# A change to a kernel

A Trainium2 kernel in raw Bass. Each change is traced through the code before it is run; then its result is given, and at the end why.

## The inputs

The reference program's inputs, by name, type and shape:

~~~text
x: float32 [32, 32, 128]
cond_64: float32 [32, 64]
fside_16xSxS_0: float32 [16, 32, 32]
mask_BxS_bk0: bool [32, 32]
mask_BxS_bf1: bool [32, 32]
L0_cond_wt: float32 [8, 128]
L0_cond_wg: float32 [8, 64]
L0_cond_w_gate: float32 [8, 128, 64]
L0_cond_w_up: float32 [8, 128, 64]
L0_cond_w_down: float32 [8, 64, 128]
L0_cond_sw_gate: float32 [128, 128]
L0_cond_sw_up: float32 [128, 128]
L0_cond_sw_down: float32 [128, 128]
L0_ffn_w_gate: float32 [128, 8]
L0_ffn_b_gate: float32 [8]
L0_ffn_W1: float32 [8, 128, 512]
L0_ffn_b1: float32 [8, 512]
L0_ffn_W2: float32 [8, 512, 128]
L0_ffn_b2: float32 [8, 128]
L1_cond_g_in: float32 [128]
L1_cond_null_attn_bias: float32 [16]
L1_cond_Wq: float32 [128, 1024]
L1_cond_Wkv: float32 [128, 128]
L1_cond_Wo: float32 [1024, 128]
L1_cond_g_out: float32 [128]
L1_ffn_gate_w: float32 [8, 128]
L1_ffn_w1: float32 [512, 8, 128]
L1_ffn_b1: float32 [8, 512]
L1_ffn_w2: float32 [128, 8, 512]
L1_ffn_b2: float32 [8, 128]
L2_cond_g_norm: float32 [128]
L2_cond_Wq: float32 [128, 1024]
L2_cond_Wkv: float32 [128, 128]
L2_cond_q_scale: float32 [64]
L2_cond_k_scale: float32 [64]
L2_cond_null_attn_bias: float32 [16]
L2_cond_w0: float32 [1, 128]
L2_cond_b0: float32 [128]
L2_cond_g0: float32 [128]
L2_cond_w1: float32 [128, 128]
L2_cond_b1: float32 [128]
L2_cond_g1: float32 [128]
L2_cond_w2: float32 [128, 16]
L2_cond_b2: float32 [16]
L2_cond_Wout: float32 [1024, 128]
L2_cond_g_out: float32 [128]
L2_ffn_ln1_w: float32 [128]
L2_ffn_ln1_b: float32 [128]
L2_ffn_ln2_w: float32 [128]
L2_ffn_ln2_b: float32 [128]
L2_ffn_w_qkv: float32 [128, 384]
L2_ffn_b_qkv: float32 [384]
L2_ffn_w_o: float32 [128, 128]
L2_ffn_b_o: float32 [128]
L2_ffn_w_gate: float32 [128, 8]
L2_ffn_w1: float32 [8, 128, 512]
L2_ffn_b1: float32 [8, 512]
L2_ffn_w2: float32 [8, 512, 128]
L2_ffn_b2: float32 [8, 128]
L3_cond_wt: float32 [8, 128]
L3_cond_wg: float32 [8, 64]
L3_cond_w_gate: float32 [8, 128, 64]
L3_cond_w_up: float32 [8, 128, 64]
L3_cond_w_down: float32 [8, 64, 128]
L3_cond_sw_gate: float32 [128, 128]
L3_cond_sw_up: float32 [128, 128]
L3_cond_sw_down: float32 [128, 128]
L3_ffn_router_w: float32 [8, 128]
L3_ffn_gate_w: float32 [8, 128, 256]
L3_ffn_gate_b: float32 [8, 256]
L3_ffn_up_w: float32 [8, 128, 256]
L3_ffn_up_b: float32 [8, 256]
L3_ffn_down_w: float32 [8, 256, 128]
L3_ffn_down_b: float32 [8, 128]
~~~

## The kernel

This version passes the check below. Parts that the changes do not touch are left out, as marked.

~~~python
from contextlib import ExitStack
import numpy as np
import concourse.bass as bass
from concourse import mybir
ALU = mybir.AluOpType
ACT = mybir.ActivationFunctionType
F32 = mybir.dt.float32
F16 = mybir.dt.float16
U8 = mybir.dt.uint8
U32 = mybir.dt.uint32
AX_X = mybir.AxisListType.X
P = 128
BATCH = 32
SEQ = 32
TOK = BATCH * SEQ
TILES = TOK // P
HALF = 512
EXPERTS = 8
WSCALE = 64.0
MASKED = -1.0e30
KEYS = SEQ + 1
# ... lines 22 to 36 left out
STAGES = ["cond0", "ffn0", "res0", "pre1", "att1", "post1", "ffn1", "res1", "pre2", "att2", "post2",
          "ln1", "self2", "ln2", "ffn2", "res2", "cond3", "ffn3", "res3"]
def expert_cols(kind):
    c = kind["chunks"]
    n_up = 2 if kind["gated"] else 1
    weights = n_up * c * P + c * P
# ... lines 43 to 48 stand in the diff
    for name, n in [
        ("ident", P), ("iota", 8), ("eps", 1), ("headmask", 4), ("ones_pair", 2), ("ones_block", P), ("causal", 4 * KEYS),
        ("posm", 1),
# ... lines 52 to 62 left out
ROWS = {}
def _row_layout():
    at = 0
# ... lines 66 to 69 left out
N_ROWS = _row_layout()
N_ATT = TOK + P + 64 + 8 * P
# ... lines 72 to 74 left out
class Chain:
    def __init__(self, eng, sem):
        self.eng, self.sem, self.n = eng, sem, 0
# ... lines 78 to 80 left out
    def wait(self):
        self.eng.wait_ge(self.sem, self.n)
    def step(self, ins):
# ... lines 84 to 89 stand in the diff
    if kind["gated"]:
        return [(0, 0, "down", 0), (1, 1, "up", 0), (4, 1, "down", 0), (5, 0, "up", 1)]
    return [(2, 1, "up", 0), (5, 1, "down", 0), (10, 0, "up", 1), (13, 0, "down", 1)]
# ... lines 93 to 99 left out
    up = (2 if kind["gated"] else 1) * kind["chunks"] * P
# ... lines 101 to 103 left out
        return dict(mask=0, weights=0, copy=1, transpose=2, spread=3, pieces=4)
    return dict(mask=0, weights=1, copy=4, transpose=4, spread=6, pieces=2)
def ffn_steps(st):
    return 2 * COND_CHUNKS if st[:4] == "cond" else 2 * EXPERTS * FFN_KINDS[int(st[3])]["chunks"]
def family(st):
    return "moe" if st[:4] == "cond" or st[:3] == "ffn" else "att" if st[:3] == "att" else \
        "self" if st[:4] == "self" else "norm"
def signals_of(st):
    if family(st) == "moe":
        cond = st[:4] == "cond"
# ... lines 114 to 125 stand in the diff
        return dict(q=16, q_sb=16, k=2, kk=1, v=1, v_sb=1, sc=8, biased=16, rowmax=8, sub=8, ex=8, rsum=8, p=16,
                    pt=8, pt_sb=8, pv=16, o=32, wo=2, zeroed=1, bm=16, sq=1, ssq=1, k_sb=1, q2=16, ss=4, rq=2)
# ... lines 128 to 134 stand in the diff
    def __getitem__(self, name):
        return self.sems[name]
    def at(self, name, n):
        return self.sems[name], n + self.before[name]
def build_program(nc, dram, out, stages=None):
    stages = STAGES if stages is None else stages
    with ExitStack() as ctx:
        def sb(name, shape, dt=F32):
            return ctx.enter_context(nc.sbuf_tensor(name, shape, dt))
# ... lines 144 to 146 left out
        rows = sb("rows", [P, N_ROWS])
# ... lines 148 to 157 left out
        STAGE_COLS = 1032
        w_stage = sb("w_stage", [P, 2 * STAGE_COLS])
        w_hi = sb("w_hi", [P, 2 * 1024], F16)
        w_lo = sb("w_lo", [P, 2 * 1024], F16)
        w_bias = sb("w_bias", [P, 2 * 12])
        RING = 4
# ... lines 164 to 168 left out
        wtd = gate_wtd[:, 2 * HALF:4 * HALF].rearrange("p (r n) -> p r n", r=2)
# ... lines 170 to 173 left out
        oT = sb("oT", [P, 16 * 512])
# ... lines 175 to 177 left out
        brow = sb("brow", [P, 2, 4, KEYS])
        att_w = sb("att_w", [P, N_ATT])
        self_w = sb("self_w", [P, N_SELF])
        p_sb, pT = h32[:, 0:2, :], h32[:, 2:4, :]
        s_sb = gate_wtd[:, 0:3 * 16 * KEYS].rearrange("p (r n) -> p r n", r=3)
        tok = sb("tok", [P, TILES, P])
        st6 = sb("st6", [P, TILES, 6])
        mv = sb("mv", [P, TILES, 2])
# ... lines 186 to 191 stand in the diff
        w16 = kbd[:, 768:832].bitcast(F16).rearrange("p (t e) -> p t e", t=TILES)
        wT16 = kbd[0:16, 832:832 + TOK // 2].bitcast(F16)
        rel = tok
        relT = oT[0:16, 0:TOK]
        psum = ctx.enter_context(nc.psum_tensor("psum", [P, 8, HALF], F32))
        def sm(name, lo=0, n=None, p=P):
            at, width = SMALL[name]
            n = width - lo if n is None else n
            return small[0:p, at + lo:at + lo + n]
        def rw(name, p=P):
            at, width = ROWS[name]
            return rows[0:p, at:at + width]
        ident = sm("ident")
        relb_dram = nc.dram_tensor("relb_scratch", [16, SEQ * SEQ], F32)
        c_small, c_rows, c_sel, c_x, c_attw1, c_attw2, c_selfw, c_mask, c_brow, c_relw, c_relr, c_nb = (
            sem(n) for n in ("c_small", "c_rows", "c_sel", "c_x", "c_attw1", "c_attw2", "c_selfw", "c_mask", "c_brow",
                             "c_relw", "c_relr", "c_nb"))
        out_done = sem("out_done")
        S, shared, count = {}, {}, {}
        for st in stages:
# ... lines 212 to 224 left out
        rel_s = {n: sem(f"rel_{n}") for n in ("h0", "t0", "t0s", "m1", "h1", "t1", "t1s", "m2", "sb", "sq", "si")}
        use_rel = "att2" in stages
        prev = {}
        before = None
        for st in stages:
# ... lines 230 to 232 left out
        for st in stages:
# ... lines 234 to 245 left out
        def ready(eng, st):
            if prev[st] is None:
                eng.wait_ge(c_x, 16)
            else:
                eng.wait_ge(S[prev[st]]["out"], OUTS[prev[st]])
        SRC, DST = {}, {}
        at = resid
        for st in stages:
# ... lines 254 to 269 left out
        def free_staging(eng, st, slot):
            users = weight_users()
            k = users.index(st)
            if k:
                u = users[k - 1]
# ... lines 275 to 297 stand in the diff
                for slot in range(2):
                    free_staging(sp, st, slot)
                    sp.dma_start(w_stage[:, slot * STAGE_COLS:slot * STAGE_COLS + cols],
                                 src[slot]).then_inc(s[f"w_dma{slot}"], 16)
# ... lines 302 to 311 left out
        def _(pool):
# ... lines 313 to 315 left out
                    pool.sem_inc(shared["moe"][n], AHEAD)
# ... lines 317 to 387 left out
            def ffn(st):
# ... lines 389 to 402 left out
                    pool.tensor_tensor(a, a, wtd[:, half, :], ALU.add).then_inc(s["acc"], 1)
# ... lines 404 to 420 left out
                for k in range(per, per + WEIGH):
                    if weighed_at(kind, k) is not None:
# ... lines 423 to 431 stand in the diff
                    pool.wait_ge(*s.at("prod", k + 1))
                    pool.wait_ge(*s.at("spread_sb", 2 * (chunk - 1) + half + 1))
                    h = h32[:, k % RING, :]
                    pool.tensor_tensor(h, h, wide[:, chunk - 1, half * HALF:(half + 1) * HALF], ALU.mult)\
                        .then_inc(s["weighed"], 1)
# ... lines 437 to 452 left out
        def _(pe):
            mm = pe.matmul
            def mm3(out, w, x, start, stop):
                mm(out, w[0], x[0], start=start, stop=False)
                mm(out, w[0], x[1], start=False, stop=False)
                return mm(out, w[1], x[0], start=False, stop=stop)
# ... lines 459 to 480 left out
            def spread(st, first, n):
                s = S[st]
                off = EXPERTS if st[:4] == "cond" else 0
                if first == 0:
                    pe.wait_ge(*s.at("wTsb", 1))
                for k in range(first, first + n):
                    e, half = k // 2, k % 2
                    if k >= 2:
                        pe.wait_ge(*s.at("spread_sb", k - 1))
                    mm(psum[:, 6 + k % 2, :], sel16[:, (off + e) * P:(off + e + 1) * P],
                       wT16[:, half * HALF:(half + 1) * HALF], start=True, stop=True).then_inc(s["spread"], 1)
            def ffn(st):
# ... lines 493 to 498 left out
                def up(i, k):
# ... lines 500 to 503 left out
                    if gated:
                        pe.wait_ge(*s.at("prod", per * i + k - 1))
                        banks = [2 * (k % 2), 2 * (k % 2) + 1]
                    else:
                        pe.wait_ge(*s.at("act", per * i + k - 3))
# ... lines 509 to 516 stand in the diff
                        pe.wait_ge(*s.at(f"w_split{slot}", 2 * i + 2))
                    pe.wait_ge(*s.at("hid", per * i + j + 1))
                    if c == 0:
                        pe.wait_ge(*s.at("wtd", 4 * i + j // C - 1))
                    w0 = slot * 1024 + (n_up * C + c) * P
# ... lines 522 to 542 left out
                for j in range(per - LAG, per):
                    down(EXPERTS // 2 - 1, j)
            def cond(st):
                s = S[st]
# ... lines 547 to 553 stand in the diff
                            pe.wait_ge(*s.at("prod", k - 1))
# ... lines 555 to 568 stand in the diff
                        mm3(psum[:, 4 + half, :], (w_hi[:, w0:w0 + P], w_lo[:, w0:w0 + P]),
                            (h_hi[:, j % RING, :], h_lo[:, j % RING, :]), chunk == 0, chunk == COND_CHUNKS - 1)\
                            .then_inc(s["down"], 1)
            def layer_norm(st):
                s = S[st]
# ... lines 574 to 582 stand in the diff
            def attention(st):
                s = S[st]
                layer = int(st[3])
                src = SRC[st]
# ... lines 587 to 645 left out
                def contexts(t):
# ... lines 647 to 649 left out
                    for bp in range(2):
# ... lines 651 to 656 stand in the diff
                    query_norms(2, 8, 8)
                    query_norms(3, 0, 16)
                for t in range(TILES + 1):
                    if t + 2 < TILES:
                        scores(t + 2)
                    if t < TILES:
# ... lines 663 to 675 stand in the diff
# ... lines 676 to 738 left out
            def relative_bias():
                pe.wait_ge(rel_s["h0"], 1)
                pe.transpose(psum[:, 0, 0:63], rel[0:63, 0, :], sm("ident", 0, 63, 63)).then_inc(rel_s["t0"], 1)
                pe.wait_ge(rel_s["t0s"], 1)
                mm(psum[0:63, 1, 0:P], rel[:, 1, 0:63], sm("relw1"), start=True, stop=True).then_inc(rel_s["m1"], 1)
                pe.wait_ge(rel_s["h1"], 1)
                pe.transpose(psum[:, 2, 0:63], rel[0:63, 2, :], sm("ident", 0, 63, 63)).then_inc(rel_s["t1"], 1)
                pe.wait_ge(rel_s["t1s"], 1)
                for part in range(2):
                    for i in range(16):
                        q = 16 * part + i
                        last = mm(psum[0:16, 3 + part, i * SEQ:(i + 1) * SEQ], sm("relw2"),
                                  rel[:, 3, 31 - q:63 - q], start=True, stop=True)
                last.then_inc(rel_s["m2"], 1)
# ... lines 753 to 774 left out
        def _(dve):
# ... lines 776 to 822 left out
            def ffn(st):
# ... lines 824 to 830 left out
                def hidden(i, k):
                    r = k % RING
                    dve.wait_ge(*s.at("act", per * i + k + 1))
                    dve.wait_ge(*s.at("down", per * i + k - RING + 1))
                    chain.step(dve.tensor_copy(h_hi[:, r, :], h32[:, r, :]))
                    tt(h_lo[:, r, :], h32[:, r, :], h_hi[:, r, :], ALU.subtract).then_inc(s["hid"], 1)
# ... lines 837 to 842 stand in the diff
                        ALU.add, ALU.mult).then_inc(s["prod"], 1)
# ... lines 844 to 855 left out
                def step(i, k, first=False):
                    if gated:
                        product(i, k)
                        if not first or k:
                            low_of_product(i, k - 1)
                    else:
                        hidden(i, k)
                    if first and k == at["mask"]:
                        router_mask(st)
                    if first and k == at["weights"]:
                        router_weights(st)
                    if first and k == at["copy"]:
                        router_copy(st)
                    y = weighed_at(kind, k)
                    if y is not None:
                        if first:
                            dve.wait_ge(*s.at("spread_sb", y + 1))
                        weigh(i, y)
                    y = weighed_at(kind, per + k)
                    if y is not None and not first:
                        weigh(i - 1, y)
# ... lines 877 to 887 left out
                if gated:
                    low_of_product(EXPERTS // 2 - 1, per - 1)
                for k in range(per, per + WEIGH):
                    if weighed_at(kind, k) is not None:
# ... lines 892 to 902 stand in the diff
                        r = k % RING
                        dve.wait_ge(*s.at("act", k + 1))
                        if k >= RING:
# ... lines 906 to 911 stand in the diff
                        router_mask(st)
                        router_weights(st)
                    if k == 2:
                        router_copy(st)
                    if k >= 2:
                        r = (k - 2) % RING
                        dve.wait_ge(*s.at("high", k - 1))
# ... lines 919 to 926 stand in the diff
                    last = dve.bn_aggr(mv[:, t, :], st6[:, t, :])
                    chain.done(last)
                chain.wait()
# ... lines 930 to 938 stand in the diff
                kv = kbd[:, :].rearrange("p (b q k) -> p b q k", q=2, k=KEYS)
                nk = sm("nk1")
# ... lines 941 to 980 left out
                def query_scales(half):
                    dve.wait_ge(*s.at("rq", half + 1))
                    r = rq[:, :].rearrange("p (g h x) -> p g h x", g=2, h=2)[:, :, half, :]
                    chain.step(ts(r, r, 1e-12, None, ALU.max))
# ... lines 985 to 991 stand in the diff
# ... lines 992 to 995 left out
                        for g2 in range(2):
# ... lines 997 to 999 left out
                            if layer == 2:
# ... lines 1001 to 1004 left out
                                src = sl
                            tt(sl, src, table, ALU.add).then_inc(s["biased"], 1)
# ... lines 1007 to 1021 stand in the diff
# ... lines 1022 to 1041 left out
                for t in range(-1, TILES + 1):
# ... lines 1043 to 1060 left out
                    if t >= 1:
# ... lines 1062 to 1068 left out
                        dve.sem_inc(s["c"], 1)
                x = keep[:, :].rearrange("p (t b i) -> p t b i", b=4, i=SEQ)
                for b in range(4):
# ... lines 1072 to 1103 stand in the diff
                if st[:3] == "res":
                    add = SRC[st]
                    if st == "res2":
# ... lines 1107 to 1113 stand in the diff
                    attention(st)
# ... lines 1115 to 1118 left out
        @block.scalar
# ... lines 1120 to 1127 stand in the diff
                s = S[st]
                scale = 1.0 if st[:4] == "cond" else 1.0 / WSCALE
                for k in range(first, first + n):
                    act.wait_ge(*s.at("spread", k + 1))
                    fn(big[:, k * HALF:(k + 1) * HALF], psum[:, 6 + k % 2, :], ACT.Copy, scale=scale)\
                        .then_inc(s["spread_sb"], 1)
# ... lines 1134 to 1138 left out
                    act.wait_ge(*S[u].at("down", ffn_steps(u)))
                    if u[:3] == "ffn":
                        act.wait_ge(*S[u].at("wtd", 2 * EXPERTS))
            def high_half(st, slot, part, i):
                s = S[st]
                kind = FFN_KINDS[int(st[3])]
                n, cols = expert_cols(kind)
                base, bias = slot * STAGE_COLS, slot * 12
                lo, hi = part_cols(kind, part)
                if part == "up":
                    act.wait_ge(*s.at(f"w_dma{slot}", 16 * (i + 1)))
                    if kind["gated"]:
                        c = kind["chunks"]
                        chain.done(fn(w_bias[:, bias + 1:bias + 1 + c], w_stage[:, base + n + 1:base + n + 1 + c],
                                      ACT.Copy, scale=WSCALE))
                        chain.done(fn(w_bias[:, bias + 1 + c:bias + 1 + 2 * c],
                                      w_stage[:, base + n + 1 + c:base + n + 1 + 2 * c], ACT.Copy))
                    else:
                        chain.done(fn(w_bias[:, bias + 1:bias + cols - n], w_stage[:, base + n + 1:base + cols],
                                      ACT.Copy))
                else:
                    chain.done(fn(w_bias[:, bias:bias + 1], w_stage[:, base + n:base + n + 1], ACT.Copy, scale=WSCALE))
                chain.step(fn(w_stage[:, base + lo:base + hi], w_stage[:, base + lo:base + hi], ACT.Copy, scale=WSCALE))
                fn(w_hi[:, slot * 1024 + lo:slot * 1024 + hi], w_stage[:, base + lo:base + hi], ACT.Copy)\
                    .then_inc(s[f"w_hi{slot}"], 1)
            def ffn(st):
# ... lines 1165 to 1185 left out
                def pair(i, first=False, last=False):
                    done = 0
                    for k in range(per):
# ... lines 1189 to 1195 stand in the diff
                            dst, bank = gate32[:, k % 2, :], 2 * (k % 2)
                        else:
                            act.wait_ge(*s.at("hid", per * i + k - RING + 1))
                            dst, bank = h32[:, k % RING, :], k % 4
# ... lines 1200 to 1218 left out
            def cond(st):
                s = S[st]
# ... lines 1221 to 1233 stand in the diff
                            act.wait_ge(*s.at("prod", j + 1))
# ... lines 1235 to 1239 left out
                for half in range(2):
                    act.wait_ge(*s.at("down", 2 * COND_CHUNKS - 1 + half))
                    fn(DST[st][:, half * HALF:(half + 1) * HALF], psum[:, 4 + half, :], ACT.Copy,
# ... lines 1243 to 1255 stand in the diff
                q = big[:, :].rearrange("p (g b h i) -> p g h b i", g=2, h=4, i=SEQ)
# ... lines 1257 to 1261 left out
                for k, (half, g2, h4) in enumerate(Q_ORDER):
# ... lines 1263 to 1266 left out
                    if layer == 2 and k == 6:
# ... lines 1268 to 1272 left out
                        act.sem_inc(s["k_sb"], 1)
# ... lines 1274 to 1279 stand in the diff
                        e = s_sb[:, (t + 1) % 3, :]
                        fn(e, e, ACT.Exp).then_inc(s["ex"], 1)
                    if 0 <= t < TILES:
                        act.wait_ge(*s.at("pt", t + 1))
                        if t >= 2:
                            act.wait_ge(*s.at("pv", 2 * t - 2))
                        fn(pT[:, t % 2, :], psum[:, 6 + t % 2, :], ACT.Copy).then_inc(s["pt_sb"], 1)
                    if t >= 1:
# ... lines 1288 to 1294 stand in the diff
                                    .then_inc(s["o"], 1)
                for half in range(2):
                    act.wait_ge(*s.at("wo", half + 1))
# ... lines 1298 to 1301 left out
            def self_attention(st):
# ... lines 1303 to 1306 left out
                for half in range(2):
                    for g in range(4):
                        r = slice(32 * g, 32 * g + 32)
                        chain.done(fn(km[r, g, half * HALF:(half + 1) * HALF], psum[r, 2 + half, :], ACT.Identity,
# ... lines 1311 to 1316 stand in the diff
                        e = s_sb[:, (t + 1) % 3, 0:512]
                        fn(e, e, ACT.Exp, scale=float(8.0 ** -0.5)).then_inc(s["ex"], 1)
                    if 0 <= t < TILES:
                        act.wait_ge(*s.at("pt", t + 1))
                        if t >= 2:
                            act.wait_ge(*s.at("pv", t - 1))
                        fn(pT[:, t % 2, :], psum[:, 2 + t % 2, :], ACT.Copy).then_inc(s["pt_sb"], 1)
                    if t >= 2:
# ... lines 1325 to 1368 stand in the diff
                elif st[:3] == "ffn":
# ... lines 1370 to 1405 left out
    cond = a("cond_64")
# ... lines 1407 to 1429 left out
    for name, (at, n) in SMALL.items():
# ... lines 1431 to 1433 left out
    rows = np.concatenate([r[n] for n in ROWS]).reshape(1, N_ROWS)
# ... lines 1435 to 1443 left out
    brow = np.zeros((4, SEQ, 2, 4, KEYS), f)
# ... lines 1445 to 1470 left out
    for layer, wo in ((1, "Wo"), (2, "Wout")):
# ... lines 1472 to 1476 left out
    wo = a("L2_ffn_w_o").reshape(4, 4, 8, P).transpose(0, 2, 1, 3).reshape(32, 4 * P)
    d["self_w"] = np.concatenate([a("L2_ffn_w_qkv"), np.concatenate([wo] * 4)], axis=1)
    return {k: np.ascontiguousarray(v) for k, v in d.items()}
def make(nc, arrays, stages=None):
    dram = {}
    for name, v in arrays.items():
        dram[name] = nc.dram_tensor(f"in_{name}", v.shape, mybir.dt.from_np(v.dtype), kind="ExternalInput").ap()
# ... lines 1484 to 1493 left out
~~~

## The check

Each version is built for the chip and then run in the instruction-level simulator with its race detector on. The run must end, and the outputs must be finite and agree with the reference within bounds. A version can fail by a data race, a semaphore race, a deadlock, NaN or inf, wrong values, a read of memory that it has not written, or a refusal by the build. The simulator fills memory that was never written with NaN and refuses most reads of bytes that still belong to an earlier tile.

## Change 1, to the kernel above

~~~diff
--- before.py
+++ after.py
@@ -43,6 +43,8 @@
     return weights, weights + 1 + n_up * c
 COND_CHUNKS = 5
 COND_COLS = COND_CHUNKS * 3 * P
+COND_PARTS = [(0, 2 * 3 * P), (2 * 3 * P, COND_COLS)]
+COND_SPREAD = {3: (0, 3), 4: (3, 3), 5: (6, 2)}
 SMALL = {}
 def _small_layout():
     at = 0
@@ -84,6 +86,7 @@
         self.done(ins)
         self.wait()
 AHEAD, AHEAD_OF = 4, ("wtd", "acc", "up", "act", "hid", "down", "prod", "high")
+COND_LAG = 4
 LAG = 3
 WEIGH = 4
 def splits(kind):
@@ -114,12 +117,12 @@
         gated = FFN_KINDS[int(st[3])]["gated"] if st[:3] == "ffn" else False
         steps, n = ffn_steps(st), 1 if cond else EXPERTS // 2
         wide = 8 if cond else 2 * EXPERTS
-        second, splits0 = (0, 1) if cond else (n, 2 * n)
+        second = 0 if cond else n
         outs = 0 if cond else 2 * EXPERTS
         return dict(logits=1, lg_sb=1, ex=1, w16=1, wT=1, wTsb=1, spread=wide, spread_sb=wide, split=1,
-                    w_dma0=16 * n, w_dma1=16 * second, w_hi0=splits0, w_hi1=2 * second, w_split0=splits0,
+                    w_dma0=16 * n, w_dma1=16 * second, w_hi0=2 * n, w_hi1=2 * second, w_split0=2 * n,
                     w_split1=2 * second,
-                    up=steps, act=steps, hid=steps, down=steps, wtd=outs, acc=outs,
+                    gate=steps if cond or gated else 0, up=steps, act=steps, hid=steps, down=steps, wtd=outs, acc=outs,
                     rep=1 if cond else 0, weighed=steps - 2 if cond else 0,
                     prod=steps if cond or gated else 0, high=steps if cond or gated else 0)
     if family(st) == "att":
@@ -128,7 +131,7 @@
     if family(st) == "self":
         return dict(zeroed=1, qkv=5, q_sb=1, k_sb=1, v_sb=1, sc=8, sub=8, ex=8, rsum=8, p=8, pt=8, pt_sb=8, pv=8, c=8,
                     ct=8, ct_sb=8, wo=4)
-    return dict(tr=1, stats=1, sq=1, norm=8, back=2)
+    return dict(tr=2, stats=1, sq=1, inv=1, norm=4, norm_act=4, back=2)
 class Signals:
     def __init__(self, sems, before, out):
         self.sems, self.before = dict(sems, out=out), dict(before, out=0)
@@ -186,6 +189,8 @@
         rstd = sb("rstd", [P, TILES])
         sq8 = sb("sq8", [P, TILES])
         rq = sb("rq", [P, BATCH * 4])
+        table_probe = sb("table_probe", [P, 1])
+        nmr = sb("nmr", [P, TILES])
         red = sb("red", [P, 2, 2, 16])
         rt = kbd[:, 0:768].rearrange("p (k n) -> p k n", n=64)
         rt_idx = sb("rt_idx", [P, 64], U32)
@@ -275,23 +280,40 @@
                 if u[:3] == "ffn":
                     eng.wait_ge(*S[u].at(f"w_split{slot}", EXPERTS))
                 else:
-                    eng.wait_ge(*S[u].at("w_split0", 1))
+                    eng.wait_ge(*S[u].at("w_split0", 2))
         @block.sync
         def _(sp):
+            def load_conditioner(st):
+                for slot in range(2):
+                    free_staging(sp, st, slot)
+                sp.dma_start(w_stage[:, 0:COND_COLS], dram[f"{st}_w"]).then_inc(S[st]["w_dma0"], 16)
             sp.dma_start(small[:, :], dram["small"]).then_inc(c_small, 16)
+            sp.dma_start(rows[:, :], dram["rows"].broadcast_to([P, N_ROWS])).then_inc(c_rows, 16)
             sp.dma_start(resid[:, :], dram["xT"]).then_inc(c_x, 16)
+            if stages[0][:4] == "cond":
+                load_conditioner(stages[0])
             sp.dma_start(sel16[:, :], dram["sel16"]).then_inc(c_sel, 16)
             sp.dma_start(ident16[:, :], dram["ident16"]).then_inc(c_sel, 16)
-            sp.dma_start(rows[:, :], dram["rows"].broadcast_to([P, N_ROWS])).then_inc(c_rows, 16)
             sp.dma_start(brow[:, :, :, :].rearrange("p l g k -> p (l g k)"), dram["brow"]).then_inc(c_brow, 16)
             sp.dma_start(mask_u8[:, :], dram["mask"].broadcast_to([P, 2 * TOK])).then_inc(c_mask, 16)
             sp.dma_start(self_w[:, :], dram["self_w"]).then_inc(c_selfw, 16)
+            first_att = next((st for st in stages if st[:3] == "att"), None)
+            if first_att:
+                sp.dma_start(att_w[:, :], dram[f"{first_att}_w"])\
+                    .then_inc(c_attw1 if first_att == "att1" else c_attw2, 16)
+            if use_rel:
+                sp.wait_ge(rel_s["sb"], 2)
+                sp.dma_start(relb_dram.ap(), relT[:, :]).then_inc(c_relw, 16)
+                sp.wait_ge(c_relw, 16)
+                sp.wait_ge(c_brow, 16)
+                table = relb_dram.ap().rearrange("(h g) (i k) -> h i g k", h=4, i=SEQ)
+                for h in range(4):
+                    sp.dma_start(brow[32 * h:32 * h + 32, 1, :, 0:SEQ], table[h]).then_inc(c_relr, 16)
             for st in weight_users():
                 s = S[st]
                 if st[:4] == "cond":
-                    for slot in range(2):
-                        free_staging(sp, st, slot)
-                    sp.dma_start(w_stage[:, 0:COND_COLS], dram[f"{st}_w"]).then_inc(s["w_dma0"], 16)
+                    if st != stages[0]:
+                        load_conditioner(st)
                     continue
                 cols = expert_cols(FFN_KINDS[int(st[3])])[1]
                 src = dram[f"{st}_w"]
@@ -423,9 +445,10 @@
                         accumulate(weighed_at(kind, k), EXPERTS // 2 - 1)
             def cond(st):
                 s = S[st]
-                pool.wait_ge(*s.at("w_hi0", 1))
-                pool.tensor_tensor(w_lo[:, 0:COND_COLS], w_stage[:, 0:COND_COLS], w_hi[:, 0:COND_COLS], ALU.subtract)\
-                    .then_inc(s["w_split0"], 1)
+                for k, (lo, hi) in enumerate(COND_PARTS):
+                    pool.wait_ge(*s.at("w_hi0", k + 1))
+                    pool.tensor_tensor(w_lo[:, lo:hi], w_stage[:, lo:hi], w_hi[:, lo:hi], ALU.subtract)\
+                        .then_inc(s["w_split0"], 1)
                 wide = big[:, 0:4 * TOK].rearrange("p (e t) -> p e t", e=4)
                 for k in range(2, 2 * COND_CHUNKS):
                     chunk, half = k // 2, k % 2
@@ -509,8 +532,8 @@
                         banks = [k % 4]
                     for u, bank in enumerate(banks):
                         w0 = slot * 1024 + (u * C + c) * P
-                        last = mm3(psum[:, bank, :], (w_hi[:, w0:w0 + P], w_lo[:, w0:w0 + P]), x, True, True)
-                    last.then_inc(s["up"], 1)
+                        mm3(psum[:, bank, :], (w_hi[:, w0:w0 + P], w_lo[:, w0:w0 + P]), x, True, True)\
+                            .then_inc(s["gate" if gated and u == 0 else "up"], 1)
                 def down(i, j):
                     slot, half, c = j // (2 * C), (j // C) % 2, j % C
                     if j % (2 * C) == 0:
@@ -547,7 +570,9 @@
                 router(st)
                 pe.wait_ge(*s.at("split", 1))
                 pe.wait_ge(*s.at("w_split0", 1))
-                for k in range(2 * COND_CHUNKS + LAG):
+                for k in range(2 * COND_CHUNKS + COND_LAG):
+                    if k == 4:
+                        pe.wait_ge(*s.at("w_split0", 2))
                     if k < 2 * COND_CHUNKS:
                         chunk, half = k // 2, k % 2
                         if k >= 2:
@@ -555,14 +580,14 @@
                         x = (in_hi[:, half * HALF:(half + 1) * HALF], in_lo[:, half * HALF:(half + 1) * HALF])
                         for u in range(2):
                             w0 = (3 * chunk + u) * P
-                            last = mm3(psum[:, 2 * (k % 2) + u, :], (w_hi[:, w0:w0 + P], w_lo[:, w0:w0 + P]), x,
-                                       True, True)
-                        last.then_inc(s["up"], 1)
+                            mm3(psum[:, 2 * (k % 2) + u, :], (w_hi[:, w0:w0 + P], w_lo[:, w0:w0 + P]), x,
+                                True, True).then_inc(s[("gate", "up")[u]], 1)
                     if k == 2:
                         transpose_weights(st)
-                        spread(st, 0, 8)
-                    if k >= LAG:
-                        j = k - LAG
+                    if k in COND_SPREAD:
+                        spread(st, *COND_SPREAD[k])
+                    if k >= COND_LAG:
+                        j = k - COND_LAG
                         chunk, half = j // 2, j % 2
                         pe.wait_ge(*s.at("hid", j + 1))
                         w0 = (3 * chunk + 2) * P
@@ -574,9 +599,10 @@
                 src = SRC[st]
                 for t in range(TILES):
                     last = pe.transpose(psum[:, t // 4, (t % 4) * P:(t % 4 + 1) * P], src[:, t * P:(t + 1) * P], ident)
-                last.then_inc(s["tr"], 1)
-                for t in range(TILES):
-                    pe.wait_ge(*s.at("norm", t + 1))
+                    if t % 4 == 3:
+                        last.then_inc(s["tr"], 1)
+                for t in (0, 4, 1, 5, 2, 6, 3, 7):
+                    pe.wait_ge(*s.at("norm" if t < 4 else "norm_act", t % 4 + 1))
                     last = pe.transpose(psum[:, 2 + t // 4, (t % 4) * P:(t % 4 + 1) * P], tok[:, t, :], ident)
                     if t % 4 == 3:
                         last.then_inc(s["back"], 1)
@@ -651,6 +677,13 @@
                         v0 = t * 256 + bp * P
                         mm(psum[:, 3 + bp, :], vbd[:, v0:v0 + P], pT[:, t % 2, :], start=True, stop=True)\
                             .then_inc(s["pv"], 1)
+                o = oT[:, :].rearrange("p (n c i) -> p c n i", c=8, i=SEQ)
+                def project(half, pairs):
+                    for c in pairs:
+                        last = mm(psum[:, half, :], Wo[:, c, :], o[:, c, 16 * half:16 * half + 16, :],
+                                  start=c == 0, stop=c == 7)
+                    if c == 7:
+                        last.then_inc(s["wo"], 1)
                 scores(0)
                 scores(1)
                 if layer == 2:
@@ -663,13 +696,12 @@
                         transposes(t)
                     if t >= 1:
                         contexts(t - 1)
+                    if t == 6:
+                        pe.wait_ge(*s.at("biased", 14))
+                    if t >= 6:
+                        project(0, ((0, 1, 2), (3, 4, 5), (6, 7))[t - 6])
                 pe.wait_ge(*s.at("o", 4 * TILES))
-                o = oT[:, :].rearrange("p (n c i) -> p c n i", c=8, i=SEQ)
-                for half in range(2):
-                    for c in range(8):
-                        last = mm(psum[:, half, :], Wo[:, c, :], o[:, c, 16 * half:16 * half + 16, :],
-                                  start=c == 0, stop=c == 7)
-                    last.then_inc(s["wo"], 1)
+                project(1, range(8))
             def self_attention(st):
                 s = S[st]
                 src = SRC[st]
@@ -837,6 +869,7 @@
                 def product(i, k):
                     slot, c, r = k // (2 * C), k % C, k % RING
                     dve.wait_ge(*s.at("act", per * i + k + 1))
+                    dve.wait_ge(*s.at("up", per * i + k + 1))
                     dve.wait_ge(*s.at("hid", per * i + k - RING + 1))
                     ub = w_bias[:, slot * 12 + 1 + c:slot * 12 + 2 + c]
                     stt(h32[:, r, :], psum[:, 2 * (k % 2) + 1, :], ub, gate32[:, k % 2, :],
@@ -892,11 +925,15 @@
                         weigh(EXPERTS // 2 - 1, weighed_at(kind, k))
                 dve.wait_ge(*s.at("acc", 2 * EXPERTS))
                 dve.sem_inc(s["out"], 1)
-            def cond(st):
+            def cond_input(st):
                 s = S[st]
                 dve.tensor_copy(nxt[0:64, :].rearrange("p (b i) -> p b i", i=SEQ),
                                 sm("condT", p=64).unsqueeze(2).broadcast_to([64, BATCH, SEQ])).then_inc(s["rep"], 1)
                 split_input(st)
+            def cond(st, prepared):
+                s = S[st]
+                if not prepared:
+                    cond_input(st)
                 router_top(st)
                 for k in range(2 * COND_CHUNKS + 2):
                     if k < 2 * COND_CHUNKS:
@@ -906,6 +943,7 @@
                             dve.wait_ge(*s.at("hid", k - RING + 1))
                         g = gate32[:, k % 2, :]
                         chain.step(stt(h32[:, r, :], g, 0.01, g, ALU.mult, ALU.max))
+                        dve.wait_ge(*s.at("up", k + 1))
                         stt(h32[:, r, :], psum[:, 2 * (k % 2) + 1, :], 1.0 / WSCALE, h32[:, r, :],
                             ALU.mult, ALU.mult).then_inc(s["prod"], 1)
                     if k == 0:
@@ -919,8 +957,9 @@
                         tt(h_lo[:, r, :], h32[:, r, :], h_hi[:, r, :], ALU.subtract).then_inc(s["hid"], 1)
             def layer_norm(st):
                 s = S[st]
-                dve.wait_ge(*s.at("tr", 1))
                 for t in range(TILES):
+                    if t % 4 == 0:
+                        dve.wait_ge(*s.at("tr", t // 4 + 1))
                     chain.done(dve.bn_stats(st6[:, t, :], psum[:, t // 4, (t % 4) * P:(t % 4 + 1) * P]))
                 chain.wait()
                 for t in range(TILES):
@@ -930,9 +969,14 @@
                 dve.sem_inc(s["stats"], 1)
                 dve.wait_ge(*s.at("sq", 1))
                 chain.step(dve.reciprocal(rstd[:, :], sq8[:, :]))
-                for t in range(TILES):
+                stt(nmr[:, :], mv[:, :, 0], -1.0, rstd[:, :], ALU.mult, ALU.mult).then_inc(s["inv"], 1)
+                for t in range(TILES // 2):
                     ts(tok[:, t, :], psum[:, t // 4, (t % 4) * P:(t % 4 + 1) * P], mv[:, t, 0:1], rstd[:, t:t + 1],
                        ALU.subtract, ALU.mult).then_inc(s["norm"], 1)
+                dve.wait_ge(*s.at("back", 2))
+                beta = sm(f"{st}_b") if st[:2] == "ln" else None
+                ts(DST[st][:, HALF:TOK], psum[:, 3, :], sm(f"{st}_g"), beta, ALU.mult,
+                   *([ALU.add] if beta is not None else [])).then_inc(s["out"], 1)
             def attention(st):
                 s = S[st]
                 layer = int(st[3])
@@ -985,7 +1029,7 @@
                     chain.step(dve.reciprocal(r, r))
                     chain.step(ts(r, r, 8.0, None, ALU.mult))
                 dve.wait_ge(*s.at("bm", 2 * TILES))
-                for t in range(-1, TILES):
+                for t in range(-1, TILES + 1):
                     if t + 1 < TILES:
                         n = t + 1
                         if layer == 2 and n % 4 == 0:
@@ -1007,15 +1051,19 @@
                         dve.wait_ge(*s.at("biased", 2 * n + 2))
                         s3 = s_sb[:, n % 3, :].rearrange("p (a k) -> p a k", k=KEYS)
                         dve.reduce_max(red[:, 0, n % 2, :], s3, AX_X).then_inc(s["rowmax"], 1)
-                    if t < 0:
-                        continue
-                    dve.wait_ge(*s.at("ex", t + 1))
-                    if t >= 2:
-                        dve.wait_ge(*s.at("p", 2 * (t - 2) + 2))
-                    s3 = s_sb[:, t % 3, :].rearrange("p (a k) -> p a k", k=KEYS)
-                    total = red[:, 1, t % 2, :]
-                    chain.step(dve.reduce_sum(total, s3, AX_X))
-                    dve.reciprocal(total, total).then_inc(s["rsum"], 1)
+                    if 0 <= t < TILES:
+                        dve.wait_ge(*s.at("ex", t + 1))
+                        if t >= 2:
+                            dve.wait_ge(*s.at("p", 2 * (t - 2) + 2))
+                        s3 = s_sb[:, t % 3, :].rearrange("p (a k) -> p a k", k=KEYS)
+                        total = red[:, 1, t % 2, :]
+                        chain.step(dve.reduce_sum(total, s3, AX_X))
+                        dve.reciprocal(total, total).then_inc(s["rsum"], 1)
+                    if t >= 1:
+                        dve.wait_ge(*s.at("pv", 2 * t))
+                        o = oT[64:128, :].rearrange("p (t m b g x) -> p t m b g x", t=TILES, m=2, b=2, g=2)
+                        src = psum[64:128, 3:5, :].rearrange("p m (g q x) -> p m g q x", g=2, q=2)[:, :, :, 1, :]
+                        ts(o[:, t - 1, :, 1, :, :], src, sm("nv1")[64:128, :], None, ALU.add).then_inc(s["o"], 1)
             def self_attention(st):
                 s = S[st]
                 qm = big[:, 0:4 * TOK].rearrange("p (b h i) -> p h b i", h=4, i=SEQ)
@@ -1072,32 +1120,37 @@
                     dve.wait_ge(*s.at("wo", b + 1))
                     stt(x[:, :, b, :], psum[:, b, 0:256].rearrange("p (t i) -> p t i", i=SEQ), sm("bo"),
                         x[:, :, b, :], ALU.add, ALU.add).then_inc(s["out"], 1)
-            def relative_bias():
+            def relative_layer(k):
                 n = 63
                 a, m, q, r0 = rel[0:n, 4, :], mv[0:n, 0, :], sq8[0:n, 0:1], rstd[0:n, 0:1]
-                for k, (g_name, b_name, dst) in enumerate([("relg0", "relb0", 0), ("relg1", "relb1", 2)]):
-                    if k == 0:
-                        chain.step(stt(a, rw("relw0", n), sm("posm", p=n), rw("relb0", n), ALU.mult, ALU.add))
-                    else:
-                        dve.wait_ge(rel_s["m1"], 1)
-                        chain.step(tt(a, psum[0:n, 1, 0:P], rw("relb1", n), ALU.add))
-                    chain.step(dve.bn_stats(st6[0:n, 0, :], a))
-                    chain.step(dve.bn_aggr(m, st6[0:n, 0, :]))
-                    dve.sem_inc(rel_s["sq"], 1)
-                    dve.wait_ge(rel_s["sq"], 2 * k + 2)
-                    chain.step(dve.reciprocal(r0, q))
-                    chain.step(ts(a, a, m[:, 0:1], r0, ALU.subtract, ALU.mult))
-                    tt(a, a, rw(g_name, n), ALU.mult).then_inc(rel_s["si"], 1)
-                    if k == 0:
-                        dve.wait_ge(rel_s["t0"], 1)
-                        dve.tensor_copy(rel[:, 1, 0:n], psum[:, 0, 0:n]).then_inc(rel_s["t0s"], 1)
-                    else:
-                        dve.wait_ge(rel_s["t1"], 1)
-                        dve.tensor_copy(rel[:, 3, 0:n], psum[:, 2, 0:n]).then_inc(rel_s["t1s"], 1)
+                g_name, b_name = (("relg0", "relb0"), ("relg1", "relb1"))[k]
+                if k == 0:
+                    chain.step(stt(a, rw("relw0", n), sm("posm", p=n), rw("relb0", n), ALU.mult, ALU.add))
+                else:
+                    dve.wait_ge(rel_s["m1"], 1)
+                    chain.step(tt(a, psum[0:n, 1, 0:P], rw("relb1", n), ALU.add))
+                chain.step(dve.bn_stats(st6[0:n, 0, :], a))
+                chain.step(dve.bn_aggr(m, st6[0:n, 0, :]))
+                dve.sem_inc(rel_s["sq"], 1)
+                dve.wait_ge(rel_s["sq"], 2 * k + 2)
+                chain.step(dve.reciprocal(r0, q))
+                chain.step(ts(a, a, m[:, 0:1], r0, ALU.subtract, ALU.mult))
+                tt(a, a, rw(g_name, n), ALU.mult).then_inc(rel_s["si"], 1)
+                if k == 0:
+                    dve.wait_ge(rel_s["t0"], 1)
+                    dve.tensor_copy(rel[:, 1, 0:n], psum[:, 0, 0:n]).then_inc(rel_s["t0s"], 1)
+                else:
+                    dve.wait_ge(rel_s["t1"], 1)
+                    dve.tensor_copy(rel[:, 3, 0:n], psum[:, 2, 0:n]).then_inc(rel_s["t1s"], 1)
             dve.wait_ge(c_small, 16)
             dve.wait_ge(c_rows, 16)
+            prepared = use_rel and stages[0][:4] == "cond"
             if use_rel:
-                relative_bias()
+                relative_layer(0)
+                if prepared:
+                    ready(dve, stages[0])
+                    cond_input(stages[0])
+                relative_layer(1)
             for st in stages:
                 ready(dve, st)
                 s = S[st]
@@ -1107,7 +1160,7 @@
                         chain.step(tt(resid[:, :], resid[:, :], keep[:, :], ALU.add))
                     tt(resid[:, :], resid[:, :], add[:, :], ALU.add).then_inc(s["out"], 1)
                 elif st[:4] == "cond":
-                    cond(st)
+                    cond(st, prepared and st == stages[0])
                 elif st[:3] == "ffn":
                     ffn(st)
                 elif st[:3] == "att":
@@ -1120,8 +1173,11 @@
         def _(act):
             chain = Chain(act, act_chain)
             fn = act.activation
+            def preload(func):
+                chain.step(fn(table_probe[:, :], sm("eps"), func))
             def router(st):
                 s = S[st]
+                preload(ACT.Exp)
                 act.wait_ge(*s.at("lg_sb", 1))
                 fn(rt[:, 7, :], rt[:, 2, :], ACT.Exp).then_inc(s["ex"], 1)
             def spread(st, first, n):
@@ -1189,7 +1245,7 @@
                         slot, c = k // (2 * C), k % C
                         for split_slot, part, nxt in splits_at(kind, k, first, last):
                             split_part(split_slot, part, i, nxt)
-                        act.wait_ge(*s.at("up", per * i + k + 1))
+                        act.wait_ge(*s.at("gate" if gated else "up", per * i + k + 1))
                         b = slot * 12 + 1 + c + (C if gated else 0)
                         if gated:
                             act.wait_ge(*s.at("prod", per * i + k - 1))
@@ -1221,13 +1277,13 @@
                 router(st)
                 for k in range(2 * COND_CHUNKS + 2):
                     if k < 2 * COND_CHUNKS:
-                        act.wait_ge(*s.at("up", k + 1))
+                        act.wait_ge(*s.at("gate", k + 1))
                         if k >= 2:
                             act.wait_ge(*s.at("prod", k - 1))
                         fn(gate32[:, k % 2, :], psum[:, 2 * (k % 2), :], ACT.Copy, scale=1.0 / WSCALE)\
                             .then_inc(s["act"], 1)
-                    if k == 2:
-                        spread(st, 0, 8)
+                    if k in COND_SPREAD:
+                        spread(st, *COND_SPREAD[k])
                     if k >= 2:
                         j = k - 2
                         if j < 2:
@@ -1243,13 +1299,16 @@
                        scale=1.0 / WSCALE).then_inc(s["out"], 1)
             def layer_norm(st):
                 s = S[st]
+                preload(ACT.Sqrt)
                 act.wait_ge(*s.at("stats", 1))
                 fn(sq8[:, :], mv[:, :, 1], ACT.Sqrt, bias=sm("eps")).then_inc(s["sq"], 1)
-                for half in range(2):
-                    act.wait_ge(*s.at("back", half + 1))
-                    kw = dict(bias=sm(f"{st}_b")) if st[:2] == "ln" else {}
-                    fn(DST[st][:, half * HALF:(half + 1) * HALF], psum[:, 2 + half, :], ACT.Identity,
-                       scale=sm(f"{st}_g"), **kw).then_inc(s["out"], 1)
+                act.wait_ge(*s.at("inv", 1))
+                for t in range(TILES // 2, TILES):
+                    fn(tok[:, t, :], psum[:, t // 4, (t % 4) * P:(t % 4 + 1) * P], ACT.Identity,
+                       bias=nmr[:, t:t + 1], scale=rstd[:, t:t + 1]).then_inc(s["norm_act"], 1)
+                act.wait_ge(*s.at("back", 1))
+                kw = dict(bias=sm(f"{st}_b")) if st[:2] == "ln" else {}
+                fn(DST[st][:, 0:HALF], psum[:, 2, :], ACT.Identity, scale=sm(f"{st}_g"), **kw).then_inc(s["out"], 1)
             def attention(st):
                 s = S[st]
                 layer = int(st[3])
@@ -1274,6 +1333,7 @@
                 if layer == 2:
                     query_roots(0)
                     query_roots(1)
+                preload(ACT.Exp)
                 for t in range(-1, TILES + 1):
                     if t + 1 < TILES:
                         act.wait_ge(*s.at("sub", t + 2))
@@ -1288,7 +1348,7 @@
                         act.wait_ge(*s.at("pv", 2 * t))
                         o = oT[:, :].rearrange("p (t m b g x) -> p t m b g x", t=TILES, m=2, b=2, g=2)
                         for b in range(2):
-                            for par in range(2):
+                            for par in range(2 - b):
                                 r, to = slice(64 * b, 64 * b + 64), slice(64 * par, 64 * par + 64)
                                 src = psum[r, 3:5, :].rearrange("p m (g q x) -> p m g q x", g=2, q=2)[:, :, :, par, :]
                                 fn(o[to, t - 1, :, b, :, :], src, ACT.Identity, bias=sm("nv1")[r, :])\
@@ -1311,6 +1371,7 @@
                                       bias=sm("bk")[r, :]))
                 chain.wait()
                 act.sem_inc(s["k_sb"], 1)
+                preload(ACT.Exp)
                 for t in range(-1, TILES + 2):
                     if t + 1 < TILES:
                         act.wait_ge(*s.at("sub", t + 2))
@@ -1325,44 +1386,45 @@
                         m = t - 2
                         act.wait_ge(*s.at("ct", m + 1))
                         fn(oT[:, m * P:(m + 1) * P], psum[:, 6 + m % 2, 0:P], ACT.Copy).then_inc(s["ct_sb"], 1)
-            def relative_bias():
+            def relative_layer(k):
                 n = 63
-                for k, dst in enumerate((0, 2)):
-                    act.wait_ge(rel_s["sq"], 2 * k + 1)
-                    fn(sq8[0:n, 0:1], mv[0:n, 0, 1:2], ACT.Sqrt, bias=sm("eps", p=n)).then_inc(rel_s["sq"], 1)
-                    act.wait_ge(rel_s["si"], k + 1)
-                    fn(rel[0:n, dst, :], rel[0:n, 4, :], ACT.Silu).then_inc(rel_s["h0" if k == 0 else "h1"], 1)
+                preload(ACT.Sqrt)
+                act.wait_ge(rel_s["sq"], 2 * k + 1)
+                fn(sq8[0:n, 0:1], mv[0:n, 0, 1:2], ACT.Sqrt, bias=sm("eps", p=n)).then_inc(rel_s["sq"], 1)
+                preload(ACT.Silu)
+                act.wait_ge(rel_s["si"], k + 1)
+                fn(rel[0:n, 2 * k, :], rel[0:n, 4, :], ACT.Silu).then_inc(rel_s["h1" if k else "h0"], 1)
+            def relative_table():
                 act.wait_ge(rel_s["m2"], 1)
                 for part in range(2):
                     fn(relT[:, part * HALF:(part + 1) * HALF], psum[0:16, 3 + part, :], ACT.Identity,
                        bias=sm("relb2", p=16)).then_inc(rel_s["sb"], 1)
-                act.wait_ge(rel_s["sb"], 2)
-                act.dma_start(relb_dram.ap(), relT[:, :]).then_inc(c_relw, 16)
-                act.wait_ge(c_relw, 16)
-                act.wait_ge(c_brow, 16)
-                src = relb_dram.ap().rearrange("(h g) (i k) -> h i g k", h=4, i=SEQ)
-                for h in range(4):
-                    act.dma_start(brow[32 * h:32 * h + 32, 1, :, 0:SEQ], src[h]).then_inc(c_relr, 16)
-            first_att = next((st for st in stages if st[:3] == "att"), None)
-            if first_att:
-                act.dma_start(att_w[:, :], dram[f"{first_att}_w"])\
-                    .then_inc(c_attw1 if first_att == "att1" else c_attw2, 16)
+            def first_split(st, k):
+                if st[:4] == "cond":
+                    act.wait_ge(*S[st].at("w_dma0", 16))
+                    lo, hi = COND_PARTS[k]
+                    chain.step(fn(w_stage[:, lo:hi], w_stage[:, lo:hi], ACT.Copy, scale=WSCALE))
+                    fn(w_hi[:, lo:hi], w_stage[:, lo:hi], ACT.Copy).then_inc(S[st]["w_hi0"], 1)
+                else:
+                    high_half(st, 0, ("up", "down")[k], 0)
             act.wait_ge(c_small, 16)
             if use_rel:
-                relative_bias()
+                relative_layer(0)
+                if family(stages[0]) != "moe":
+                    relative_layer(1)
+                    relative_table()
             for st in stages:
                 if st[:3] == "res":
                     continue
                 if family(st) == "moe":
                     halves_free(st)
-                    if st[:4] == "cond":
-                        act.wait_ge(*S[st].at("w_dma0", 16))
-                        src = w_stage[:, 0:COND_COLS]
-                        chain.step(fn(src, src, ACT.Copy, scale=WSCALE))
-                        fn(w_hi[:, 0:COND_COLS], src, ACT.Copy).then_inc(S[st]["w_hi0"], 1)
-                    else:
-                        high_half(st, 0, "up", 0)
-                        high_half(st, 0, "down", 0)
+                    with_rel = use_rel and st == stages[0]
+                    first_split(st, 0)
+                    if with_rel:
+                        relative_layer(1)
+                    first_split(st, 1)
+                    if with_rel:
+                        relative_table()
                 ready(act, st)
                 if st[:4] == "cond":
                     cond(st)
~~~

### Trace

1. The hunks, in order.
- Constants: COND_PARTS splits 1920 columns at 768; COND_SPREAD and COND_LAG = 4 are new.
- `signals_of`: cond has `w_hi0`=2 and `w_split0`=2; `gate` is new; norm gets `tr`=2, `inv`, `norm`=4, `norm_act`=4.
- Buffers: `table_probe` and `nmr`, 36 bytes per partition.
- SP: load order, `att_w` and the relative-table DMAs move here from ACT.
- Pool: the conditioner low half comes in two parts.
- PE: `gate`/`up` signals, cond schedule, layer norm order, attention `project`.
- DVE: extra `up` waits, `cond_input` moved, half of the norm work, one quarter of the context copies, `relative_layer`.
- ACT: `gate` waits, preloads, other norm half, three context copies, `relative_layer`, `relative_table` and `first_split` reordered.

2. Conditioner counts. ACT increments `w_hi0` twice, Pool waits 1 and 2 and increments `w_split0` twice, and `free_staging` waits 2. PE waits 1 before k=0 and 2 at k=4. Steps k=0..3 use chunks 0 and 1, columns 0..767. Step k=4 is chunk 2, starting at 768. Each part is ready before its read. `down(0)` at k=4 uses chunk 0.

3. Does the cond schedule stall? PE k=2 transposes the router weights. PE k=3 sends its up, then `spread(0,3)`, which waits `wTsb` from DVE k=2. That DVE step needs `act` 3 and `up` 3, both from step 2. Spread index 2 waits `spread_sb` 1, which ACT makes in its own k=3 after `gate` 4, already sent. At k=4, indices 3,4,5 wait `spread_sb` 2,3,4; at k=5, 6 and 7 wait 5 and 6. Pool's j=2 needs `spread_sb` 1, supplied at ACT k=3; j=9 needs 8, supplied at ACT k=5. PE `down(j)` at k=j+4 needs `hid` j+1 from DVE step j+2, which is behind. The last is k=13, j=9. No cycle is visible.

4. `gate` against `up`. PE writes banks 2*(k%2) and 2*(k%2)+1. ACT reads the even one after `gate`, DVE the odd one after `act` and `up`. PE rewrites after `prod` k-1, and `prod` follows `act`. While PE fills the odd bank ACT reads the even one, so the banks differ. In the gated ffn, ACT at k=5 rewrites slot 0's up weights, last read at k=3; it has seen `gate` for k=4. The Trainium skill (TensorE: Matmul & The Clock Gate) says matmuls complete in program order, so k=3 has finished.

5. Layer norm. DVE reads bank 0 after `tr` 1 while PE fills bank 1. After the statistics DVE normalises tiles 0..3 from bank 0, and ACT tiles 4..7 from bank 1 after `inv`. `nmr` is -mean*rstd and is written by the instruction that increments `inv`. PE's order 0,4,1,5,2,6,3,7 increments `back` after tile 3 (bank 2 complete) and after tile 7 (bank 3 complete). ACT reads bank 2 after 1, DVE bank 3 after 2. `out` still totals 2. Values and banks close.

6. SP order. SP waits `rel_s["sb"]` 2 before later weights. With the default STAGES the first is cond0, and its weights are issued earlier by `load_conditioner(stages[0])`. ACT therefore reaches `relative_table` without later SP work. The DMA reads `relT`, which is in `oT`. SP waits `c_relw` before issuing ffn0's weights, and ACT waits for those before att1 writes `oT`. This closes for the full list.

7. Start of ACT and PE, real order. ACT now runs `relative_layer(0)`, `first_split(st, 0)`, `relative_layer(1)`, `first_split(st, 1)`, then `relative_table()`. The last reads `psum[0:16, 3 + part, :]`, banks 3 and 4, after `m2`. PE runs its relative work to `m2`, then cond0. What keeps PE's cond writes behind those reads? Formerly `w_hi0` was incremented after the whole relative work, so `w_split0` 1 implied the reads were finished. Now `w_hi0` 1 comes from `first_split(st, 0)`, before `relative_table`.

8. PE's first trips. It waits `split` 1 (DVE, now prepared early) and `w_split0` 1 (Pool, after part 0). k=0 writes banks 0 and 1. k=1 has no `prod` wait, since that begins at k=2, and with u=1 it writes `2 * (k % 2) + u` = bank 3. The first ACT product that PE would need after `relative_table` is `ex` or `act`, and those reach it only through `prod` 1 at k=2 or the weights transpose. ACT may still be in `first_split(st, 1)`, two passes over 1152 columns, when PE writes bank 3. Part 0 of the table can then be read while it is written, or after. Bank 4 is first written by `down(0)` at k=4, behind `prod`, so that one is ordered. PE's `router` body and the lines between its relative work and the stages are left out; no printed line supplies a wait on `sb` for PE.

9. Attention counts. ACT gives three `o` increments per tile and DVE one, total 32 = 4*TILES. The DVE copy covers b=1, par=1, partitions 64..127 to 64..127, exactly the one ACT dropped. The extra trip t=8 waits `pv` 16, which `contexts(7)` supplies. DVE at step t gives `rsum` t+1 before waiting `pv` 2t, so `transposes(t)` is not held up.

10. Do both engines touch one bank together? ACT, after `pv` 2t, reads `psum[r, 3:5, :]` with r = 64..127 for b=1, par=0. DVE, after the same `pv` 2t, reads `psum[64:128, 3:5, :]`. No wait orders them. The addresses differ only by `par` within the same banks and quadrants. The Trainium skill (PSUM — Partial Sum Buffer) says ACT and DVE accesses to one bank and quadrant collide, reads against reads included. ACT performs two b=0 copies first, so actual overlap depends on timing, but nothing excludes it. This is a second bank conflict.

11. `project(0)` reads n 0..15, `oT` columns 0..4095, tiles 0..3, from t=6 on. The wait in `contexts` that would cover it, and the banks of `scores`, are left out. `biased` 14 covers scores 0..6. Bank 0 accumulates with start at c=0 and stop at c=7, `wo` is incremented once per half, and the sums are unchanged.

12. Preloads read `eps` after `c_small` and write `table_probe` under `chain.step`, so each is complete before the next.

13. Weighing. The counts and schedules hold. Met first is bank 3 in cond0: ACT's `relative_table` read against PE's up for k=1, whose old order through `w_hi0` has been removed. The shared-bank reads of ACT and DVE in att1 come later. Both are unordered PSUM accesses. The forecast is a data race, with doubt left by PE's unprinted lines and by whether reads alone are reported.

Verdict before the run: it fails with a data race (chance of passing: 36 in 100).

### Result

The version failed with a data race.

~~~text
PsumBankConflict: PSUM bank conflict (core 0): Activation READ(psum) and the earlier DVE READ(psum) both use PSUM bank 3, partitions 64-95, and nothing orders them: the earlier instruction is DVE instruction #299 and engine Activation is only synchronized with DVE instructions through #298.
Prior Instruction I-4150 : DVE TensorScalarPtr wait:S[att_pv]>=2 out=[dt.float32@oT_set+524544:[[8192, 64], [512, 2], [1, 256]]] in=[dt.float32@psum_set+263808:[[4096, 64], [256, 4], [1, 128]], dt.float32@small_set+51653:[[797, 64], [1, 1]]] op0=AluOpType.add reverse0=False op1=AluOpType.bypass reverse1=False apply_transpose=False is_tensor_scalar_addr=False is_scalar_tensor_tensor=False is_tensor_tensor_scan=False negate_second_output=False  update:S[att_o]++1
Current Instruction I-6379 : ACT Activation out=[dt.float32@oT_set+256:[[8192, 64], [512, 2], [1, 256]]] in=[dt.float32@psum_set+263680:[[4096, 64], [256, 4], [1, 128]], dt.float32@small_set+51653:[[797, 64], [1, 1]], 1, 0] func=ActivationFunctionType.Identity  update:S[att_o]++1
~~~

## Trying a fix

Step 10 found it. DVE #299 waits `att_pv` >= 2 and reads bank 3, partitions 64-95; ACT I-6379 reads there too, synchronized only through #298. The `range(2 - b)` split omitted an order. A repair must finish ACT's `b=1` copy before DVE's, leaving `b=0` free.

~~~diff
--- before.py
+++ after.py
@@ -1062,4 +1062,5 @@
                     if t >= 1:
                         dve.wait_ge(*s.at("pv", 2 * t))
+                        dve.wait_ge(*s.at("o", 4 * t - 3))
                         o = oT[64:128, :].rearrange("p (t m b g x) -> p t m b g x", t=TILES, m=2, b=2, g=2)
                         src = psum[64:128, 3:5, :].rearrange("p m (g q x) -> p m g q x", g=2, q=2)[:, :, :, 1, :]
@@ -1348,5 +1349,5 @@
                         act.wait_ge(*s.at("pv", 2 * t))
                         o = oT[:, :].rearrange("p (t m b g x) -> p t m b g x", t=TILES, m=2, b=2, g=2)
-                        for b in range(2):
+                        for b in (1, 0):
                             for par in range(2 - b):
                                 r, to = slice(64 * b, 64 * b + 64), slice(64 * par, 64 * par + 64)
~~~

Before trip t's copy DVE has given t-1 `o` increments, so `o` 4*t-3 needs 3*t-2 from ACT: the first, now `b=1`, copy of that tile. ACT's remaining copies read `psum` partitions 0-63. ACT needs only DVE work placed before this wait, so no cycle is visible. PE likely holds the next context behind all four increments. Main doubts: that left-out wait, and later stages the first fault may have hidden. Chance of passing: 77 in 100.

The patched version passed the check.

The pass confirms that the `o` wait and ACT's `(1, 0)` order close the reported conflict; the patched version was not run on a chip. This cures the fault: DVE's copy now follows ACT's `b=1` copy. It gives up the overlap of those two, and DVE's queue now also waits for what ACT does before that copy; DVE's share and the chance to run beside the `b=0` copies stay. The order across tiles rests on lines that are left out, likely PE's wait before the next context. The sentence "A repair must finish ACT's `b=1` copy before DVE's" was too strict: the opposite order would also have kept the two apart. Neither hunk was tested alone.

## Why change 1 failed

The rule comes from the message and from the Trainium skill (PSUM — Partial Sum Buffer): two engines may not be on one bank and quadrant at once, reads included. Before the change, `for par in range(2)` left all four copies to ACT, so one queue made them. A chip can be harmed: by that page, overlapping reads raise `PSUM_COLLISION` and mostly return wrong data. Whether they overlap depends on timing.

The trace in hindsight. The forecast of a data race was right, but step 13 put a wrong cause first. Step 10 holds the real fault. Step 13 is false in "Met first is bank 3 in cond0": the reported conflict is in attention. The patched version keeps the same order of `first_split` and `relative_table`, and the check reports nothing there. Likely a left-out line orders it, a gap that steps 7 and 8 left open. So step 8's "Part 0 of the table can then be read while it is written, or after" and step 13's "Both are unordered PSUM accesses" are not borne out either. Step 10's "This is a second bank conflict" is false too: it is the only one any run shows. Step 13's doubt whether reads alone are reported is settled: they are. Step 4's last read at k=3 and step 11 rested on left-out lines.

To carry over. When work on PSUM is divided between two engines, check that accesses which no wait orders lie in different banks or different 32-partition quadrants; different columns are not enough, even for two reads.
